# A change to a kernel

A Trainium2 kernel in Tile for eight cores. Each change is traced through the code before it is run; then its result is given, and at the end why.

## The inputs

From the reference program:

~~~python
kernel_name = 'mk_prb_d1_jaxref_r8_14e9fd'
_drawn_inputs = setup_float32
def setup_float32(seed: int=0):
    np.random.seed(seed)
    _w = jnp.asarray
    def _L0_attn_setup():
        import jax, jax.numpy as jnp
        import numpy as np
        B, T = (4, 256)
        D_MODEL = 128
        N_HEADS = 8
        HEAD_DIM = 32
        KV_LRANK = 64
        def _orthogonalize_per_head(w):
            chunks = w.reshape(N_HEADS, HEAD_DIM, D_MODEL)
            def ns(m):
                A = m @ m.T
                Bm = 1.5 * jnp.eye(HEAD_DIM, dtype=m.dtype) - 0.5 * A
                return Bm @ m
            return jax.vmap(ns)(chunks).reshape(w.shape)
        key = jax.random.key(0)
        ks = jax.random.split(key, 6)
        def lin(k, out_dim, in_dim):
            bound = 1.0 / np.sqrt(in_dim)
            return jax.random.uniform(k, (out_dim, in_dim), jnp.float32, -bound, bound)
        Wq = _orthogonalize_per_head(lin(ks[0], N_HEADS * HEAD_DIM, D_MODEL))
        return {'x': jax.random.normal(ks[1], (B, T, D_MODEL), jnp.float32), 'Wq': Wq, 'Wkv_down': lin(ks[2], KV_LRANK, D_MODEL), 'Wk_up': lin(ks[3], N_HEADS * HEAD_DIM, KV_LRANK), 'Wv_up': lin(ks[4], N_HEADS * HEAD_DIM, KV_LRANK), 'Wo': lin(ks[5], D_MODEL, N_HEADS * HEAD_DIM)}
    _L0_attn_in = _L0_attn_setup()
    def _L0_ffn_setup():
        import jax, jax.numpy as jnp
        import numpy as np
        TOP_K = 2
        key = jax.random.key(0)
        ks = jax.random.split(key, 5)
        B, T, D, F, E = (2, 256, 128, 512, 8)
        x = jax.random.normal(ks[0], (B, T, D), dtype=jnp.float32)
        router_w = jax.random.normal(ks[1], (D, E + 1), dtype=jnp.float32) * 0.02
        router_b = jax.random.normal(ks[2], (E + 1,), dtype=jnp.float32) * 0.02
        w1 = jax.random.normal(ks[3], (E, D, F), dtype=jnp.float32) * 0.02
        w2 = jax.random.normal(ks[4], (E, F, D), dtype=jnp.float32) * 0.02
        return {'x': x, 'router_w': router_w, 'router_b': router_b, 'w1': w1, 'w2': w2}
    _L0_ffn_in = _L0_ffn_setup()
    _d = {'L0_attn_x': _L0_attn_in['x'], 'L0_attn_Wq': _L0_attn_in['Wq'], 'L0_attn_Wkv_down': _L0_attn_in['Wkv_down'], 'L0_attn_Wk_up': _L0_attn_in['Wk_up'], 'L0_attn_Wv_up': _L0_attn_in['Wv_up'], 'L0_attn_Wo': _L0_attn_in['Wo'], 'L0_ffn_router_w': _L0_ffn_in['router_w'], 'L0_ffn_router_b': _L0_ffn_in['router_b'], 'L0_ffn_w1': _L0_ffn_in['w1'], 'L0_ffn_w2': _L0_ffn_in['w2']}
    _x0 = _d['L0_attn_x']
    _d['L0_attn_x'] = jax.random.normal(jax.random.fold_in(jax.random.key(0), 1), (4, 1024, 128), dtype=_x0.dtype)
    del _x0
    return _d
def setup_float32(seed=0):
    import zlib
    import numpy as np
    out = dict(_drawn_inputs(seed))
    spreads = {}
    factors = {'L0_attn_Wq': 7.567,
     'L0_attn_Wkv_down': 7.632,
     'L0_attn_Wk_up': 7.562,
     'L0_attn_Wv_up': 6.046,
     'L0_attn_Wo': 6.062,
     'L0_ffn_router_b': 36.296,
     'L0_ffn_w1': 45.68,
     'L0_ffn_w2': 41.517,
     'L0_ffn_router_w': 8.0}
    for name, (base, spread) in spreads.items():
        noise = np.random.default_rng([zlib.crc32(name.encode()), seed]).standard_normal(out[name].shape)
        drawn = base * np.exp(spread * noise) if base else spread * noise
        out[name] = jnp.asarray(drawn.astype(out[name].dtype))
    for name, factor in factors.items():
        out[name] = (out[name] * factor).astype(out[name].dtype)
    return out
def setup_inputs():
    return {k: jnp.asarray(v).astype(jnp.bfloat16) for k, v in setup_float32(0).items()}
~~~

## The kernel

This version passes the check below. Lines that stand in the diff are not repeated here, as marked.

~~~python
from concourse import mybir
import concourse.bass as bass
from concourse.masks import make_identity
dt = mybir.dt
AF = mybir.ActivationFunctionType
ALU = mybir.AluOpType
AX = mybir.AxisListType
F32, BF, FH = dt.float32, dt.bfloat16, dt.float16
SCALE = 32 ** -0.5
EULER = 2.718281828459045
def input_shard_spec():
    return {"L0_attn_x": (("core_a", "core_b"), None, None)}
def kernel(tc, ins, outs):
    nc = tc.nc
    out = outs[0]
    x = ins["L0_attn_x"]
    PE, ACT, DVE, POOL, SP = nc.tensor, nc.scalar, nc.vector, nc.gpsimd, nc.sync
# ... lines 18 to 297 stand in the diff
            cc.remote_dma_broadcast_einops(every[:], res[:].rearrange("p n d -> p (n d)"), remote_sem=recv, repeat="R p f -> S p R f")
            cc.wait_inc(recv, 16, acquire=[every[:]])
        SP.dma_start(out=out.rearrange("b (h p n) d -> p (b h) (n d)", h=2, p=128, n=4), in_=every[:])
~~~

## The check

Each version is built for the chip and then run in the instruction-level simulator with its race detector on. The run must end, and the outputs must be finite and agree with the reference within bounds. A version can fail by a data race, a semaphore race, a deadlock, NaN or inf, wrong values, a read of memory that it has not written, or a refusal by the build. The simulator fills memory that was never written with NaN and refuses most reads of bytes that still belong to an earlier tile. Tile gives a tile its slot at its first write; tiles of one tag take their slots in the order in which the code first writes them, while other ready work may be reordered; a deadlock over slots is found when the kernel is built. The race detector takes semaphore waits and drains, with what follows from them, as order. Queue order serves between TensorE's matmuls and transposes, except in the row-tile case below; on another engine it does not order a compute instruction's write after an earlier compute instruction's read, whatever the distance. It also counts as data races, when nothing orders them, two engines on one PSUM bank and 32-partition quadrant, reads included; two matmuls from different row tiles of one tiling mode into one bank and quadrant; and two Pool instructions in which different Q7 cores both read or both write the same 16 partitions, the cores being counted from each operand's start partition. A wait on an engine's compute instruction covers its earlier compute instructions. Most reads of SBUF or PSUM bytes last written under another tensor's name are refused, padding included.

## Change 1, to the kernel above

~~~diff
--- before.py
+++ after.py
@@ -18,280 +18,378 @@
     pid = nc.partition_id()
     half = pid % 2
     with tc.tile_pool(name="sb", bufs=1) as sb, \
-         tc.tile_pool(name="pp", bufs=6) as pp, \
-         tc.tile_pool(name="big", bufs=3, space=bass.MemoryType.PSUM) as big, \
+         tc.tile_pool(name="pp", bufs=16) as pp, \
+         tc.tile_pool(name="psE", bufs=2, space=bass.MemoryType.PSUM) as psE, \
+         tc.tile_pool(name="psS", bufs=3, space=bass.MemoryType.PSUM) as psS, \
          tc.tile_pool(name="one", bufs=1, space=bass.MemoryType.PSUM) as one:
-        def ps(shape, dtype, name):
-            return big.tile(shape, dtype, name=name, tag="big")
+        def pE(shape, dtype, name):
+            return psE.tile(shape, dtype, name=name, tag="E")
+        def pS(shape, dtype, name):
+            return psS.tile(shape, dtype, name=name, tag="S")
+        xv = x[0].rearrange("(h p n) d -> h p n d", h=2, p=128, n=4)
         x_all = sb.tile([128, 8, 128], BF, name="x_all")
-        xv = x[0].rearrange("(h p n) d -> p h n d", h=2, p=128, n=4)
-        SP.dma_start(out=x_all[:, 0:4, :], in_=xv[:, 0])
-        SP.dma_start(out=x_all[:, 4:8, :], in_=xv[:, 1])
-        wq_r = sb.tile([128, 2, 128], BF, name="wq_r")
-        ACT.dma_start(out=wq_r[:], in_=ins["L0_attn_Wq"].rearrange("(j p) d -> p j d", p=128))
-        wkd = sb.tile([64, 128], BF, name="wkd")
-        ACT.dma_start(out=wkd[:], in_=ins["L0_attn_Wkv_down"][:, :])
+        SP.dma_start(out=x_all[:, 0:4, :], in_=xv[bass.ds(half, 1)].rearrange("h p n d -> p (h n) d"))
         wku_r = sb.tile([128, 2, 64], BF, name="wku_r")
         ACT.dma_start(out=wku_r[:], in_=ins["L0_attn_Wk_up"].rearrange("(j p) d -> p j d", p=128))
         wvu_r = sb.tile([128, 2, 64], BF, name="wvu_r")
         ACT.dma_start(out=wvu_r[:], in_=ins["L0_attn_Wv_up"].rearrange("(j p) d -> p j d", p=128))
-        w1 = sb.tile([128, 8, 512], BF, name="w1")
-        w1v = ins["L0_ffn_w1"].rearrange("e d f -> d e f")
-        SP.dma_start(out=w1[:, 0:2, :], in_=w1v[:, 0:2])
+        SP.dma_start(out=x_all[:, 4:8, :], in_=xv[bass.ds(1 - half, 1)].rearrange("h p n d -> p (h n) d"))
+        wkd = sb.tile([64, 128], BF, name="wkd")
+        SP.dma_start(out=wkd[:], in_=ins["L0_attn_Wkv_down"][:, :])
+        wq_r = sb.tile([128, 2, 128], BF, name="wq_r")
+        SP.dma_start(out=wq_r[:], in_=ins["L0_attn_Wq"].rearrange("(j p) d -> p j d", p=128))
         rw = sb.tile([128, 9], BF, name="rw")
         SP.dma_start(out=rw[:], in_=ins["L0_ffn_router_w"][:, :])
         rb = sb.tile([1, 9], BF, name="rb")
         SP.dma_start(out=rb[:], in_=ins["L0_ffn_router_b"].rearrange("(a e) -> a e", a=1))
-        SP.dma_start(out=w1[:, 2:5, :], in_=w1v[:, 2:5])
-        SP.dma_start(out=w1[:, 5:8, :], in_=w1v[:, 5:8])
+        w1 = sb.tile([128, 8, 512], BF, name="w1")
+        w1v = ins["L0_ffn_w1"].rearrange("e d f -> d e f")
+        for e in range(0, 8, 2):
+            SP.dma_start(out=w1[:, e:e + 2, :], in_=w1v[:, e:e + 2])
+        wo_r = sb.tile([128, 256], BF, name="wo_r")
+        SP.dma_start(out=wo_r[:], in_=ins["L0_attn_Wo"][:, :])
         w2 = sb.tile([128, 8, 4, 128], BF, name="w2")
         w2v = ins["L0_ffn_w2"].rearrange("e (p c) d -> p e c d", c=4)
         SP.dma_start(out=w2[:, 0:4], in_=w2v[:, 0:4])
         SP.dma_start(out=w2[:, 4:8], in_=w2v[:, 4:8])
-        wo_r = sb.tile([128, 256], BF, name="wo_r")
-        SP.dma_start(out=wo_r[:], in_=ins["L0_attn_Wo"][:, :])
-        idb = sb.tile([128, 128], BF, name="idb")
-        make_identity(nc, idb[:])
-        idh = sb.tile([128, 128], FH, name="idh")
-        DVE.tensor_copy(idh[:], idb[:])
-        ones = sb.tile([128, 128], BF, name="ones")
-        POOL.memset(ones[:], 1.0)
-        wqT = sb.tile([128, 4, 128], FH, name="wqT")
-        POOL.memset(wqT[:], 0.0)
-        wkT = sb.tile([128, 4, 128], FH, name="wkT")
-        POOL.memset(wkT[:], 0.0)
-        kb = sb.tile([128, 1], F32, name="kb")
-        POOL.memset(kb[:], 0.0)
-        POOL.memset(kb[32:33, :], 1.0)
-        POOL.memset(kb[96:97, :], 1.0)
-        nm = sb.tile([128, 4, 4, 128], FH, name="nm")
-        POOL.memset(nm[:], 0.0)
-        ebase = sb.tile([128, 4, 9], F32, name="ebase")
-        POOL.memset(ebase[:], EULER)
-        mhalf = sb.tile([128, 8], F32, name="mhalf")
-        POOL.memset(mhalf[:], -0.5)
-        iot = sb.tile([128, 9], F32, name="iot")
-        POOL.iota(iot[:], [[1, 9]], base=0, channel_multiplier=0, allow_small_or_imprecise_dtypes=True)
-        ACT.preload_act_table(AF.Gelu)
-        t0 = ps([128, 256], BF, "t0")
-        for j in range(2):
-            PE.transpose(t0[:, j * 128:(j + 1) * 128], wq_r[:, j, :], idb[:])
-        ACT.activation(wqT[:].rearrange("d p (h w) -> d p h w", h=2)[:, :, :, 0:32],
-                       t0[:].rearrange("d (p h w) -> d p h w", p=4, h=2), AF.Copy, scale=SCALE)
-        t1 = ps([64, 512], BF, "t1")
-        for j in range(2):
-            PE.transpose(t1[:, j * 128:(j + 1) * 128], wku_r[:, j, :], idb[:])
-            PE.transpose(t1[:, 256 + j * 128:256 + (j + 1) * 128], wvu_r[:, j, :], idb[:])
-        wkvT = sb.tile([64, 512], BF, name="wkvT")
-        ACT.copy(wkvT[:], t1[:])
-        t2 = ps([128, 512], F32, "t2")
-        PE.matmul(t2[:], wkd[:], wkvT[:], start=True, stop=True)
-        ACT.copy(wkT[:].rearrange("d p (h w) -> d p h w", h=2)[:, :, :, 0:32],
-                 t2[:, 0:256].rearrange("d (p h w) -> d p h w", p=4, h=2))
-        wvT = sb.tile([128, 256], FH, name="wvT")
-        ACT.copy(wvT[:], t2[:, 256:512])
-        st = sb.tile([128, 8, 6], F32, name="st")
-        mv = sb.tile([128, 8, 2], F32, name="mv")
-        for n in range(8):
-            DVE.bn_stats(st[:, n, :], x_all[:, n, :])
-        for n in range(8):
-            DVE.bn_aggr(mv[:, n, :], st[:, n, :])
-        ve = sb.tile([128, 8], F32, name="ve")
-        DVE.tensor_scalar(ve[:], mv[:, :, 1], 1e-5, None, ALU.add)
-        rstd = sb.tile([128, 8], F32, name="rstd")
-        POOL.tensor_tensor(rstd[:], ve[:], mhalf[:], ALU.pow)
-        xn = sb.tile([128, 8, 128], FH, name="xn")
-        for n in range(8):
-            DVE.tensor_scalar(xn[:, n, :], x_all[:, n, :], mv[:, n, 0:1], rstd[:, n:n + 1], ALU.subtract, ALU.mult)
-        xnT = sb.tile([128, 1024], FH, name="xnT")
-        for g in range(2):
-            t3 = ps([128, 512], FH, "t3")
+        with tc.manual_schedule(engines={mybir.EngineType.PE, mybir.EngineType.Activation, mybir.EngineType.DVE, mybir.EngineType.Pool}):
+            wz = sb.tile([128, 512], BF, name="wz")
+            DVE.memset(wz[:], 0.0)
+            idb = sb.tile([128, 128], BF, name="idb")
+            make_identity(nc, idb[:])
+            ACT.preload_act_table_set("natural_log_exp_and_others")
+            epsb = sb.tile([128, 1], F32, name="epsb")
+            DVE.memset(epsb[:], 1e-5)
+            ones = sb.tile([128, 128], BF, name="ones")
+            POOL.memset(ones[:], 1.0)
+            wqT = sb.tile([128, 4, 128], FH, name="wqT")
+            DVE.memset(wqT[:], 0.0)
+            wkT = sb.tile([128, 4, 128], FH, name="wkT")
+            DVE.memset(wkT[:], 0.0)
+            idh = sb.tile([128, 128], FH, name="idh")
+            POOL.tensor_copy(idh[:], idb[:])
+            kb = sb.tile([128, 1], F32, name="kb")
+            POOL.memset(kb[:], 0.0)
+            POOL.memset(kb[32:33, :], 1.0)
+            POOL.memset(kb[96:97, :], 1.0)
+            iot = sb.tile([128, 9], F32, name="iot")
+            POOL.iota(iot[:], [[1, 9]], base=0, channel_multiplier=0, allow_small_or_imprecise_dtypes=True)
+            v = sb.tile([128, 8, 8, 33], FH, name="v")
+            POOL.memset(v[:, :, :, 32:33], 1.0)
+            nm = sb.tile([128, 4, 4, 128], FH, name="nm")
+            tw = pE([128, 1024], F32, "tw")
+            for i in range(9):
+                PE.matmul(tw[:, 0:512], wz[:, 0:128], wz[:], start=True, stop=True)
+            t1 = pS([64, 512], BF, "t1")
+            for j in range(2):
+                PE.transpose(t1[:, j * 128:(j + 1) * 128], wku_r[:, j, :], idb[:])
+                PE.transpose(t1[:, 256 + j * 128:256 + (j + 1) * 128], wvu_r[:, j, :], idb[:])
+            wkvT = sb.tile([64, 512], BF, name="wkvT")
+            ACT.copy(wkvT[:], t1[:])
+            st = sb.tile([128, 8, 6], F32, name="st")
+            mv = sb.tile([128, 8, 2], F32, name="mv")
+            rstd = sb.tile([128, 8], F32, name="rstd")
+            lv = sb.tile([128, 8], F32, name="lv")
+            nmr = sb.tile([128, 8], F32, name="nmr")
+            xn = sb.tile([128, 8, 128], FH, name="xn")
+            xnT = sb.tile([128, 1024], FH, name="xnT")
+            xq = xnT[:, 0:512]
+            def stats(g):
+                for n in range(4 * g, 4 * g + 4):
+                    DVE.bn_stats(st[:, n, :], x_all[:, n, :])
+            def aggr(g):
+                for n in range(4 * g, 4 * g + 4):
+                    DVE.bn_aggr(mv[:, n, :], st[:, n, :])
+            def root(g):
+                s_ = slice(4 * g, 4 * g + 4)
+                ACT.activation(lv[:, s_], mv[:, s_, 1], AF.Ln, bias=epsb[:])
+                ACT.activation(rstd[:, s_], lv[:, s_], AF.Exp, scale=-0.5)
+            def xn_dve(n):
+                DVE.tensor_scalar(xn[:, n, :], x_all[:, n, :], mv[:, n, 0:1], rstd[:, n:n + 1], ALU.subtract, ALU.mult)
+            def xn_act(n):
+                ACT.activation(xn[:, n, :], x_all[:, n, :], AF.Identity, bias=nmr[:, n:n + 1], scale=rstd[:, n:n + 1])
+            def mknmr(g):
+                s_ = slice(4 * g, 4 * g + 4)
+                DVE.scalar_tensor_tensor(nmr[:, s_], mv[:, s_, 0], -1.0, rstd[:, s_], ALU.mult, ALU.mult)
+            def xpose(g):
+                t3 = pS([128, 512], FH, "t3")
+                for n in range(4):
+                    PE.transpose(t3[:, n * 128:(n + 1) * 128], xn[:, g * 4 + n, :], idh[:])
+                DVE.tensor_copy(xnT[:, g * 512:(g + 1) * 512], t3[:])
+            stats(0)
+            aggr(0)
+            root(0)
+            t4 = pS([128, 512], BF, "t4")
             for n in range(4):
-                PE.transpose(t3[:, n * 128:(n + 1) * 128], xn[:, g * 4 + n, :], idh[:])
-            (DVE.tensor_copy if g == 0 else ACT.copy)(xnT[:, g * 512:(g + 1) * 512], t3[:])
-        xq = sb.tile([128, 512], FH, name="xq")
-        DVE.tensor_copy(xq[:], xnT[:, bass.ds(half * 512, 512)])
-        qT, kT = [], []
-        v = sb.tile([128, 8, 256], FH, name="v")
-        def proj_qk(p):
-            tq = ps([128, 512], F32, "tq")
-            PE.matmul(tq[:], wqT[:, p, :], xq[:], start=True, stop=True)
-            q = sb.tile([128, 512], FH, name=f"qT{p}")
-            DVE.tensor_copy(q[:], tq[:])
-            qT.append(q)
-            tk = ps([128, 1024], F32, "tk")
-            for c in range(2):
-                PE.matmul(tk[:, c * 512:(c + 1) * 512], wkT[:, p, :], xnT[:, c * 512:(c + 1) * 512], start=True, stop=True)
-            k = sb.tile([128, 1024], FH, name=f"kT{p}")
-            if p == 0:
-                ACT.activation(k[:], tk[:], AF.Identity, bias=kb[:])
-            else:
-                DVE.tensor_scalar(k[:], tk[:], kb[:], None, ALU.add)
-            kT.append(k)
-        def proj_v(g):
-            tv = ps([128, 4, 256], F32, "tv")
+                PE.transpose(t4[:, n * 128:(n + 1) * 128], x_all[:, n, :], idb[:])
+            xrT = sb.tile([128, 512], BF, name="xrT")
+            DVE.tensor_copy(xrT[:], t4[:])
+            stats(1)
+            t0 = pE([128, 256], BF, "t0")
+            for j in range(2):
+                PE.transpose(t0[:, j * 128:(j + 1) * 128], wq_r[:, j, :], idb[:])
+            t2 = pS([128, 512], F32, "t2")
+            PE.matmul(t2[:], wkd[:], wkvT[:], start=True, stop=True)
+            t5 = pS([128, 6, 16], F32, "t5")
             for n in range(4):
-                PE.matmul(tv[:, n, :], xnT[:, (4 * g + n) * 128:(4 * g + n + 1) * 128], wvT[:], start=True, stop=True)
-            DVE.tensor_copy(v[:, 4 * g:4 * g + 4, :], tv[:])
-        hT = sb.tile([128, 8, 4, 512], BF, name="hT")
-        def ffn1(e, c2):
-            th = ps([128, 2, 512], F32, "th")
-            for i in range(2):
-                c = c2 * 2 + i
-                PE.matmul(th[:, i, :], w1[:, e, :].rearrange("d (p c) -> d c p", c=4)[:, c, :], xq[:], start=True, stop=True)
-            ACT.activation(hT[:, e, 2 * c2:2 * c2 + 2, :], th[:], AF.Gelu)
-        mx = sb.tile([128, 4, 2, 4, 2], F32, name="mx")
-        qA = {}
-        def smax(p, n, c):
-            tS = ps([128, 2, 512], F32, "tS")
-            for h in range(2):
-                PE.matmul(tS[:, h, :], qT[p][64 * h:64 * h + 64, n * 128:(n + 1) * 128],
-                          kT[p][64 * h:64 * h + 64, c * 512:(c + 1) * 512], start=True, stop=True)
-            DVE.tensor_reduce(mx[:, p, c, n, :], tS[:], AX.X, ALU.max, negate=True)
-        def fin_max(p):
-            DVE.tensor_tensor(nm[:, p].rearrange("q n (a b) -> q n a b", a=2)[:, :, :, 32], mx[:, p, 0], mx[:, p, 1], ALU.min)
-            tm = ps([128, 512], FH, "tm")
+                PE.matmul(t5[:, n, 0:9], xrT[:, n * 128:(n + 1) * 128], rw[:], start=True, stop=True)
+            PE.matmul(t5[:, 4, 0:9], ones[:], rw[:], start=True, stop=True)
+            PE.matmul(t5[:, 5, 0:9], ones[0:1, :], rb[:], start=True, stop=True)
+            mknmr(0)
+            xn_act(1)
+            xn_dve(0)
+            xn_dve(2)
+            xn_dve(3)
+            ACT.activation(wqT[:].rearrange("d p (h w) -> d p h w", h=2)[:, :, :, 0:32],
+                           t0[:].rearrange("d (p h w) -> d p h w", p=4, h=2), AF.Copy, scale=SCALE)
+            ACT.copy(wkT[:].rearrange("d p (h w) -> d p h w", h=2)[:, :, :, 0:32],
+                     t2[:, 0:256].rearrange("d (p h w) -> d p h w", p=4, h=2))
+            wvT = sb.tile([128, 256], FH, name="wvT")
+            aggr(1)
+            root(1)
+            lg = sb.tile([128, 6, 9], F32, name="lg")
+            DVE.tensor_copy(lg[:], t5[:, :, 0:9])
+            xpose(0)
+            qT, kT, qA, Pt, avt = {}, {}, {}, {}, {}
+            hT = sb.tile([128, 8, 4, 512], BF, name="hT")
+            mx = sb.tile([128, 4, 2, 4, 2], F32, name="mx")
+            woT = sb.tile([64, 4, 128], FH, name="woT")
+            G = sb.tile([128, 8, 512], BF, name="G")
+            def proj_q(p):
+                tq = pS([128, 512], F32, "tq")
+                PE.matmul(tq[:], wqT[:, p, :], xq, start=True, stop=True)
+                qT[p] = sb.tile([128, 512], FH, name=f"qT{p}")
+                DVE.tensor_copy(qT[p][:], tq[:])
+            def proj_k(p, c):
+                if c == 0:
+                    kT[p] = sb.tile([128, 1024], FH, name=f"kT{p}")
+                tk = pS([128, 512], F32, "tk")
+                PE.matmul(tk[:], wkT[:, p, :], xnT[:, c * 512:(c + 1) * 512], start=True, stop=True)
+                ACT.activation(kT[p][:, c * 512:(c + 1) * 512], tk[:], AF.Identity, bias=kb[:])
+            def proj_kk(p):
+                kT[p] = sb.tile([128, 1024], FH, name=f"kT{p}")
+                tk = pE([128, 1024], F32, "tk")
+                for c in range(2):
+                    PE.matmul(tk[:, c * 512:(c + 1) * 512], wkT[:, p, :], xnT[:, c * 512:(c + 1) * 512], start=True, stop=True)
+                ACT.activation(kT[p][:], tk[:], AF.Identity, bias=kb[:])
+            def proj_v(g):
+                tv = pE([128, 4, 256], F32, "tv")
+                for n in range(4):
+                    PE.matmul(tv[:, n, :], xnT[:, (4 * g + n) * 128:(4 * g + n + 1) * 128], wvT[:], start=True, stop=True)
+                ACT.copy(v[:, 4 * g:4 * g + 4, :, 0:32], tv[:].rearrange("k n (h w) -> k n h w", w=32))
+            def ffn1(e, c2):
+                th = pE([128, 2, 512], F32, "th")
+                for i in range(2):
+                    c = c2 * 2 + i
+                    PE.matmul(th[:, i, :], w1[:, e, :].rearrange("d (p c) -> d c p", c=4)[:, c, :], xq, start=True, stop=True)
+                ACT.activation(hT[:, e, 2 * c2:2 * c2 + 2, :], th[:], AF.Gelu)
+            def smax(p, n, c):
+                tS = [pS([128, 512], F32, "tS") for _ in range(2)]
+                for h in range(2):
+                    PE.matmul(tS[h][:], qT[p][64 * h:64 * h + 64, n * 128:(n + 1) * 128],
+                              kT[p][64 * h:64 * h + 64, c * 512:(c + 1) * 512], start=True, stop=True)
+                for h in range(2):
+                    DVE.tensor_reduce(mx[:, p, c, n, h:h + 1], tS[h][:], AX.X, ALU.max, negate=True)
+            def fin_max(p):
+                DVE.tensor_tensor(nm[:, p].rearrange("q n (a b) -> q n a b", a=2)[:, :, :, 32], mx[:, p, 0], mx[:, p, 1], ALU.min)
+                tm = pS([128, 512], F32, "tm")
+                PE.matmul(tm[:], wqT[:, p, :], xq, start=True, stop=False, skip_group_check=True)
+                for n in range(4):
+                    PE.matmul(tm[:, n * 128:(n + 1) * 128], nm[:, p, n, :], idh[:], start=False, stop=True, skip_group_check=True)
+                qA[p] = sb.tile([128, 512], FH, name=f"qA{p}")
+                DVE.tensor_copy(qA[p][:], tm[:])
+            acc = one.tile([128, 4, 128], F32, name="acc")
+            first = [True]
+            def acc_mm(n, lhsT, rhs, stop=False):
+                PE.matmul(acc[:, n, :], lhsT, rhs, start=first[0], stop=stop, skip_group_check=True)
+                first[0] = False
+            def expu(p, kt):
+                tE = pE([128, 2, 512], F32, "tE")
+                for h in range(2):
+                    PE.matmul(tE[:, h, :], kT[p][64 * h:64 * h + 64, kt * 128:(kt + 1) * 128],
+                              qA[p][64 * h:64 * h + 64, :], start=True, stop=True)
+                P = pp.tile([128, 2, 512], BF, name="P")
+                ACT.activation(P[:], tE[:], AF.Exp)
+                Pt[p, kt] = P
+            def avmm(p, kt):
+                if kt == 0:
+                    avt[p] = pS([128, 4, 2, 33], F32, "av")
+                P = Pt[p, kt]
+                for n in range(4):
+                    for h in range(2):
+                        PE.matmul(avt[p][:, n, h, :], P[:, h, n * 128:(n + 1) * 128], v[:, kt, 2 * p + h, :],
+                                  start=(kt == 0 and n == 0 and h == 0), stop=(kt == 7), skip_group_check=True)
+            at_ = {}
+            def norm1(p):
+                a = avt[p]
+                R = sb.tile([128, 4, 2], F32, name=f"R{p}")
+                DVE.reciprocal(R[:], a[:, :, :, 32])
+                at = sb.tile([128, 4, 2, 32], FH, name=f"at{p}")
+                DVE.tensor_tensor(at[:], a[:, :, :, 0:32], R[:].unsqueeze(3).to_broadcast([128, 4, 2, 32]), ALU.mult)
+                at_[p] = at
+            def norm2(p):
+                tt = pS([64, 512], FH, "tt")
+                for n in range(4):
+                    PE.transpose(tt[:, n * 128:(n + 1) * 128], at_[p][:, n].rearrange("q h w -> q (h w)"), idh[:])
+                aT = sb.tile([64, 512], FH, name=f"aT{p}")
+                DVE.tensor_copy(aT[:], tt[:])
+                at_[p] = aT
+            def norm3(p):
+                for n in range(4):
+                    acc_mm(n, at_[p][:, n * 128:(n + 1) * 128], woT[:, p, :], stop=(p == 3))
+            def ffn2(i):
+                e, c = divmod(i, 4)
+                for n in range(4):
+                    acc_mm(n, hT[:, e, c, n * 128:(n + 1) * 128], w2[:, e, c, :])
+            proj_k(0, 0)
+            proj_q(0)
+            b49 = [128, 4, 9]
+            T49 = lambda nm_: sb.tile(b49, F32, name=nm_)
+            lo, l1, l2, l3, u, ex, g1, g2, g = [T49(q) for q in ("lo", "l1", "l2", "l3", "u", "ex", "g1", "g2", "g")]
+            POOL.tensor_tensor(l1[:], lg[:, 4:5, :].to_broadcast(b49), mv[:, 0:4, 0:1].to_broadcast(b49), ALU.mult)
+            POOL.tensor_tensor(l2[:], lg[:, 0:4, :], l1[:], ALU.subtract)
+            POOL.tensor_tensor(l3[:], l2[:], rstd[:, 0:4].unsqueeze(2).to_broadcast(b49), ALU.mult)
+            POOL.tensor_tensor(lo[:], l3[:], lg[:, 5:6, :].to_broadcast(b49), ALU.add)
+            m8 = sb.tile([128, 4, 8], F32, name="m8")
+            i8 = sb.tile([128, 4, 8], dt.uint32, name="i8")
+            i8f = sb.tile([128, 4, 2], F32, name="i8f")
+            zs = sb.tile([128, 4], F32, name="zs")
             for n in range(4):
-                PE.transpose(tm[:, n * 128:(n + 1) * 128], nm[:, p, n, :], idh[:])
-            a = sb.tile([128, 512], FH, name=f"qA{p}")
-            DVE.tensor_tensor(a[:], tm[:], qT[p][:], ALU.add)
-            qA[p] = a
-        acc = one.tile([128, 4, 128], F32, name="acc")
-        first = [True]
-        def acc_mm(n, lhsT, rhs, stop=False):
-            PE.matmul(acc[:, n, :], lhsT, rhs, start=first[0], stop=stop, skip_group_check=True)
-            first[0] = False
-        av = one.tile([128, 512], F32, name="av")
-        pend = {}
-        def expu(p, kt):
-            tE = ps([128, 2, 512], F32, "tE")
-            for h in range(2):
-                PE.matmul(tE[:, h, :], kT[p][64 * h:64 * h + 64, kt * 128:(kt + 1) * 128],
-                          qA[p][64 * h:64 * h + 64, :], start=True, stop=True)
-            P = pp.tile([128, 2, 512], BF, name="P")
-            ACT.activation(P[:], tE[:], AF.Exp)
-            for h in range(2):
-                PE.matmul(av[32 * h:32 * h + 32, :], ones[:, 0:32], P[:, h, :], start=kt == 0, stop=kt == 7, skip_group_check=True)
-            for h in range(2):
-                PE.matmul(av[64 + 32 * h:96 + 32 * h, :], v[:, kt, 64 * p + 32 * h:64 * p + 32 * h + 32], P[:, h, :],
-                          start=kt == 0, stop=kt == 7, skip_group_check=True)
-        woT = sb.tile([128, 4, 128], BF, name="woT")
-        R = sb.tile([128, 512], F32, name="R")
-        def norm(p):
-            DVE.reciprocal(R[64:128, :], av[0:64, :])
-            a = pp.tile([128, 512], BF, name="aT")
-            DVE.tensor_tensor(a[64:128, :], av[64:128, :], R[64:128, :], ALU.mult)
+                DVE.max(m8[:, n, :], lo[:, n, :])
+            POOL.tensor_tensor(u[:], lo[:], m8[:, :, 0:1].to_broadcast(b49), ALU.subtract)
+            ACT.activation(ex[:], u[:], AF.Exp)
+            ACT.preload_act_table(AF.Gelu)
             for n in range(4):
-                acc_mm(n, a[64:128, n * 128:(n + 1) * 128], woT[64:128, p, :], stop=(p == 3))
-        proj_qk(0)
-        ffn1(0, 0)
-        smax(0, 0, 0)
-        ffn1(0, 1)
-        smax(0, 0, 1)
-        t4 = ps([128, 1024], BF, "t4")
-        for n in range(8):
-            PE.transpose(t4[:, n * 128:(n + 1) * 128], x_all[:, n, :], idb[:])
-        xrT = sb.tile([128, 512], BF, name="xrT")
-        DVE.tensor_copy(xrT[:], t4[:, bass.ds(half * 512, 512)])
-        t5 = ps([128, 6, 16], F32, "t5")
-        for n in range(4):
-            PE.matmul(t5[:, n, 0:9], xrT[:, n * 128:(n + 1) * 128], rw[:], start=True, stop=True)
-        PE.matmul(t5[:, 4, 0:9], ones[:], rw[:], start=True, stop=True)
-        PE.matmul(t5[:, 5, 0:9], ones[0:1, :], rb[:], start=True, stop=True)
-        lg = sb.tile([128, 6, 9], F32, name="lg")
-        DVE.tensor_copy(lg[:], t5[:, :, 0:9])
-        mq = sb.tile([128, 4, 2], F32, name="mq")
-        DVE.tensor_scalar(mq[:, :, 0], mv[:, bass.ds(half * 4, 4), 0], -1.0, None, ALU.mult)
-        DVE.tensor_copy(mq[:, :, 1], rstd[:, bass.ds(half * 4, 4)])
-        lo = sb.tile([128, 4, 9], F32, name="lo")
-        for n in range(4):
-            DVE.scalar_tensor_tensor(lo[:, n, :], lg[:, 4, :], mq[:, n, 0:1], lg[:, n, :], ALU.mult, ALU.add)
-        for n in range(4):
-            DVE.scalar_tensor_tensor(lo[:, n, :], lo[:, n, :], mq[:, n, 1:2], lg[:, 5, :], ALU.mult, ALU.add)
-        lm = sb.tile([128, 4], F32, name="lm")
-        DVE.tensor_reduce(lm[:], lo[:], AX.X, ALU.max)
-        DVE.tensor_tensor(lo[:], lo[:], lm[:].unsqueeze(2).to_broadcast([128, 4, 9]), ALU.subtract)
-        pe_ = sb.tile([128, 4, 9], F32, name="pe_")
-        POOL.tensor_tensor(pe_[:], ebase[:], lo[:], ALU.pow)
-        psum_ = sb.tile([128, 4], F32, name="psum_")
-        DVE.tensor_reduce(psum_[:], pe_[:], AX.X, ALU.add)
-        DVE.reciprocal(psum_[:], psum_[:])
-        m8 = sb.tile([128, 4, 8], F32, name="m8")
-        i8 = sb.tile([128, 4, 8], dt.uint32, name="i8")
-        for n in range(4):
-            DVE.max(m8[:, n, :], lo[:, n, :])
-            DVE.max_index(i8[:, n, :], m8[:, n, :], lo[:, n, :])
-        i8f = sb.tile([128, 4, 2], F32, name="i8f")
-        DVE.tensor_copy(i8f[:], i8[:, :, 0:2])
-        g = sb.tile([128, 4, 9], F32, name="g")
-        g2 = sb.tile([128, 4, 9], F32, name="g2")
-        ib = iot[:].unsqueeze(1).to_broadcast([128, 4, 9])
-        DVE.tensor_tensor(g[:], ib, i8f[:, :, 0:1].to_broadcast([128, 4, 9]), ALU.is_equal)
-        DVE.tensor_tensor(g2[:], ib, i8f[:, :, 1:2].to_broadcast([128, 4, 9]), ALU.is_equal)
-        DVE.tensor_tensor(g[:], g[:], g2[:], ALU.add)
-        DVE.tensor_tensor(g[:], g[:], pe_[:], ALU.mult)
-        DVE.tensor_tensor(g[:], g[:], psum_[:].unsqueeze(2).to_broadcast([128, 4, 9]), ALU.mult)
-        gb = sb.tile([128, 4, 8], BF, name="gb")
-        DVE.tensor_copy(gb[:], g[:, :, 0:8])
-        t6 = ps([8, 512], BF, "t6")
-        for n in range(4):
-            PE.transpose(t6[:, n * 128:(n + 1) * 128], gb[:, n, :], idb[:])
-        gT = sb.tile([8, 512], BF, name="gT")
-        DVE.tensor_copy(gT[:], t6[:])
-        gdram = nc.dram_tensor("gdram", [8, 512], BF)
-        SP.dma_start(out=gdram[:, :], in_=gT[:])
-        G = sb.tile([128, 8, 512], BF, name="G")
-        SP.dma_start(out=G[:], in_=gdram[:, :].flatten().rearrange("(a n) -> a n", a=1).to_broadcast([128, 4096]).rearrange("p (e t) -> p e t", e=8))
-        base = sb.tile([128, 4, 128], F32, name="base")
-        xqt = sb.tile([128, 4, 128], BF, name="xqt")
-        xnq = sb.tile([128, 4, 128], FH, name="xnq")
-        POOL.tensor_copy(xqt[:], x_all[:, bass.ds(half * 4, 4), :])
-        POOL.tensor_copy(xnq[:], xn[:, bass.ds(half * 4, 4), :])
-        POOL.tensor_tensor(base[:], xnq[:], g[:, :, 8:9].to_broadcast([128, 4, 128]), ALU.mult)
-        POOL.tensor_tensor(base[:], base[:], xqt[:], ALU.add)
-        def gate(e):
-            for c in range(4):
-                POOL.tensor_tensor(hT[:, e, c, :], hT[:, e, c, :], G[:, e, :], ALU.mult)
-        def ffn2(e):
-            for c in range(4):
-                for n in range(4):
-                    acc_mm(n, hT[:, e, c, n * 128:(n + 1) * 128], w2[:, e, c, :])
-        t7 = ps([128, 512], BF, "t7")
-        for p in range(4):
-            PE.transpose(t7[64:128, p * 128:(p + 1) * 128], wo_r[:, 64 * p:64 * p + 64], idb[:])
-        DVE.tensor_copy(woT[64:128].rearrange("a p d -> a (p d)"), t7[64:128, :])
-        units = [(p, n, c) for p in range(4) for n in range(4) for c in range(2)]
-        fu = [(e, c2) for e in range(8) for c2 in range(2)]
-        ui = 2
-        def next_max():
-            nonlocal ui
-            if ui >= 32:
-                return
-            if ui // 8 == len(qT):
-                proj_qk(ui // 8)
-            smax(*units[ui])
-            ui += 1
-            if ui % 8 == 0:
-                fin_max(ui // 8 - 1)
-        gate(0)
-        for fi in range(2, 16):
-            ffn1(*fu[fi])
-            if fi % 2 == 1:
-                gate(fu[fi][0])
-            next_max()
-        proj_v(0)
-        proj_v(1)
-        fe = 0
-        for p in range(4):
-            for kt in range(8):
-                next_max()
-                expu(p, kt)
-                if kt % 4 == 3 and fe < 8:
-                    ffn2(fe)
-                    fe += 1
-            norm(p)
-        res = sb.tile([128, 4, 128], BF, name="res")
-        DVE.tensor_tensor(res[:], acc[:], base[:], ALU.add)
+                DVE.max_index(i8[:, n, :], m8[:, n, :], lo[:, n, :])
+            xn_dve(4)
+            xn_dve(5)
+            xn_dve(6)
+            xn_dve(7)
+            smax(0, 0, 0)
+            xpose(1)
+            proj_k(0, 1)
+            ffn1(0, 0)
+            DVE.tensor_copy(i8f[:], i8[:, :, 0:2])
+            ib = iot[:].unsqueeze(1).to_broadcast(b49)
+            DVE.tensor_reduce(zs[:], ex[:], AX.X, ALU.add)
+            DVE.tensor_tensor(g1[:], ib, i8f[:, :, 0:1].to_broadcast(b49), ALU.is_equal)
+            DVE.tensor_tensor(g2[:], ib, i8f[:, :, 1:2].to_broadcast(b49), ALU.is_equal)
+            DVE.reciprocal(zs[:], zs[:])
+            POOL.tensor_tensor(g1[:], g1[:], g2[:], ALU.add)
+            POOL.tensor_tensor(g1[:], ex[:], g1[:], ALU.mult)
+            POOL.tensor_tensor(g[:], g1[:], zs[:].unsqueeze(2).to_broadcast(b49), ALU.mult)
+            gb = sb.tile([128, 4, 8], BF, name="gb")
+            POOL.tensor_copy(gb[:], g[:, :, 0:8])
+            POOL.memset(nm[:, 0], 0.0)
+            POOL.memset(nm[:, 1:4], 0.0)
+            smax(0, 1, 0)
+            ACT.copy(wvT[:], t2[:, 256:512])
+            def gates():
+                t6 = pS([8, 512], BF, "t6")
+                for n in range(4):
+                    PE.transpose(t6[:, n * 128:(n + 1) * 128], gb[:, n, :], idb[:])
+                gT = sb.tile([8, 512], BF, name="gT")
+                DVE.tensor_copy(gT[:], t6[:])
+                gdram = nc.dram_tensor("gdram", [8, 512], BF)
+                SP.dma_start(out=gdram[:, :], in_=gT[:])
+                SP.dma_start(out=G[:], in_=gdram[:, :].flatten().rearrange("(a n) -> a n", a=1).to_broadcast([128, 4096]).rearrange("p (e t) -> p e t", e=8))
+            def wout():
+                t7 = pS([64, 512], BF, "t7")
+                for p in range(4):
+                    PE.transpose(t7[:, p * 128:(p + 1) * 128], wo_r[:, 64 * p:64 * p + 64], idb[:])
+                DVE.tensor_copy(woT[:].rearrange("a p d -> a (p d)"), t7[:])
+            alane = [("g", e, c2) for e in range(8) for c2 in range(2)][1:] + [("x", p, kt) for p in range(4) for kt in range(8)]
+            alane.insert(2, ("k", 1))
+            alane.insert(7, ("k", 2))
+            alane.insert(10, ("v", 0))
+            alane.insert(12, ("v", 1))
+            alane.insert(16, ("k", 3))
+            dlane = [(0, n, 0) for n in range(2, 4)] + [(0, n, 1) for n in range(4)]
+            for p in range(1, 4):
+                dlane += [(p, n, c) for n in range(4) for c in range(2)]
+            tA, tD = 0.0, 0.0
+            ai, di = 0, 0
+            gated = set()
+            av_todo = []
+            f2 = 0
+            step = 0
+            sdone = {0: 2, 1: 0, 2: 0, 3: 0}
+            fin = {}
+            def filler():
+                nonlocal f2, tD
+                if av_todo:
+                    av_todo.pop(0)()
+            while ai < len(alane) or di < len(dlane):
+                can_a = ai < len(alane)
+                if can_a and alane[ai][0] == "x" and alane[ai][1] not in fin:
+                    can_a = False
+                if can_a and alane[ai][0] == "x":
+                    tA = max(tA, fin[alane[ai][1]] + 1.0)
+                if can_a and (tA <= tD or di >= len(dlane)):
+                    it = alane[ai]
+                    ai += 1
+                    if it[0] == "g":
+                        ffn1(it[1], it[2])
+                        tA += 0.93
+                        if it[2] == 1:
+                            e = it[1]
+                            for c2 in range(2):
+                                POOL.tensor_tensor(hT[:, e, 2 * c2:2 * c2 + 2, :], hT[:, e, 2 * c2:2 * c2 + 2, :],
+                                                   G[:, e, :].unsqueeze(1).to_broadcast([128, 2, 512]), ALU.mult)
+                    elif it[0] == "k":
+                        proj_kk(it[1])
+                        tA += 1.0
+                    elif it[0] == "v":
+                        proj_v(it[1])
+                        tA += 0.95
+                    else:
+                        _, p, kt = it
+                        expu(p, kt)
+                        tA += 0.93
+                        if p == 3:
+                            if kt > 0:
+                                avmm(p, kt - 1)
+                        elif kt == 7:
+                            av_todo += [lambda p=p, i=i: (avmm(p, 2 * i), avmm(p, 2 * i + 1)) for i in range(4)]
+                            av_todo += [lambda p=p: norm1(p), lambda p=p: norm2(p), lambda p=p: norm3(p)]
+                        if f2 < 32 and (p > 0 or kt > 3):
+                            ffn2(f2)
+                            f2 += 1
+                        filler()
+                else:
+                    p, n, c = dlane[di]
+                    if p not in qT:
+                        proj_q(p)
+                        tD += 0.6
+                    smax(p, n, c)
+                    tD += 1.2
+                    di += 1
+                    sdone[p] += 1
+                    if sdone[p] == 8:
+                        fin_max(p)
+                        tD += 0.8
+                        fin[p] = tD
+                    if di == 1:
+                        gates()
+                        tD += 0.4
+                    if di == 6:
+                        wout()
+                        tD += 0.4
+                    filler()
+            while av_todo:
+                filler()
+            while f2 < 32:
+                ffn2(f2)
+                f2 += 1
+            avmm(3, 7)
+            norm1(3)
+            norm2(3)
+            norm3(3)
+            base = sb.tile([128, 4, 128], F32, name="base")
+            POOL.tensor_tensor(base[:], xn[:, 0:4], g[:, :, 8:9].to_broadcast([128, 4, 128]), ALU.mult)
+            POOL.tensor_tensor(base[:], base[:], x_all[:, 0:4], ALU.add)
+            res = sb.tile([128, 4, 128], BF, name="res")
+            DVE.tensor_tensor(res[:], acc[:], base[:], ALU.add)
         every = sb.tile([128, 8, 512], BF, name="every")
         with tc.collective(replica_groups=[list(range(8))], shared_outs=[every[:]], sems=1) as cc:
             (recv,) = cc.sems
~~~

### Trace

1. The hunk, in order.
 - Pools: `pp` goes from 6 to 16 buffers. `big` is replaced by `psE` (2 buffers, tag E) and `psS` (3 buffers, tag S); `one` now holds only `acc`.
 - Loads: `x_all` takes the core's own half first, through `bass.ds(half, 1)` and `bass.ds(1 - half, 1)`. The weight loads are reordered.
 - Everything up to `res` sits inside `tc.manual_schedule` for PE, Activation, DVE and Pool.
 - Setup: `rstd` by Ln and Exp, `v` as [128, 8, 8, 33] with a ones column, `xq` as a view of `xnT`, nine warm-up matmuls on `tw`.
 - Attention: `smax` uses two S tiles, `fin_max` accumulates in PSUM, `avmm` collects sums in column 32, and `norm` splits in three.
 - Router: most arithmetic moves to Pool. `gates()` and `wout()` become functions.
 - Driver: a `while` loop with lanes `alane` and `dlane` and modelled times `tA`, `tD`.

2. PSUM space. An E tile such as `[128, 1024]` F32 is 4096 B, two banks; two buffers make four banks. An S tile is at most 2048 B, one bank; three make three. `av` is 4*2*33*4 = 1056 B. `acc` is 2048 B, one bank. The sum is 4 + 3 + 1 = 8, all of PSUM and no more.

3. Does the held `t2` starve the S slots? It is read by the late `ACT.copy(wvT[:], t2[:, 256:512])`, after `smax(0, 1, 0)`. The first S tiles are t1, t4, t2, with t5 taking t1's slot once `wkvT` is copied. After that t3, tk, tq and the pairs of `tS` need at most two slots at once, and t5, t4 and t3 free theirs by DVE copies that come earlier in DVE order. With slots taken from a free pool the two remaining ones rotate, so no cycle appears. `av` likewise leaves two slots for an `smax` pair. At p = 3 `avt[2]` and `avt[3]` can overlap, but every `smax` is then done, since `fin[3]` gates the exps, and one slot serves `tt`.

4. Accumulation flags. In `avmm` only `kt == 0 and n == 0 and h == 0` has `start`. The Trainium skill's PSUM page says such a matmul clears the bits of the whole bank over the quadrants it writes. M is 128, so all four quadrants are cleared, and the other column groups overwrite first and then add. `fin_max` starts on all 512 columns and then adds four transposes through `idh`; rows 32 and 96 of q are zero from `wqT`, so the bias row holds the negated maximum. `acc` uses one `first` flag on the same principle.

5. Row tiles. The two `smax` matmuls contract partitions 0-63 and 64-127. They write separate S tiles, hence separate banks. `tE[:, h, :]` also gives each h its own bank. `norm3` always contracts partitions 0-63, so no second 64-row tile enters `acc`.

6. Token order. Own tokens are columns 0:512 of `xnT`, so `xq`, `base` and the router use indices 0:4. Keys and values share one permuted order, to which softmax is indifferent.

7. Operand legality. `DVE.tensor_tensor(at[:], a[:, :, :, 0:32], R...)` has one PSUM input and one SBUF input, within the one-PSUM-input rule. The Pool operations read only SBUF, such as `lg`, `mv`, `rstd`, `ex`, `hT`, `G`. `xv[bass.ds(half, 1)].rearrange("h p n d -> p (h n) d")` merges a dimension of size 1 with n; the Trainium skill does not say how the builder treats it, so nothing is concluded.

8. Driver, first trip. Question: is every tile that a lane reads written by an earlier call? The list is `[("g", e, c2) ...][1:] + ...`, so `alane[0]` is `("g", 0, 1)`, because (0, 0) was dropped in favour of the explicit `ffn1(0, 0)`. The first insert is at index 2 and leaves index 0 alone. At entry `tA = tD = 0.0`, and the test `can_a and (tA <= tD or ...)` is 0.0 <= 0.0, true. The A branch goes first.

9. That trip runs `ffn1(0, 1)`, sets tA to 0.93, and finds `it[2] == 1`. It then issues, for c2 of 0 and 1, `POOL.tensor_tensor(hT[:, e, 2 * c2:2 * c2 + 2, :], ..., G[:, e, :].unsqueeze(1).to_broadcast([128, 2, 512]), ALU.mult)` with e = 0. `hT[:, 0]` is complete, from `ffn1(0, 0)` and `ffn1(0, 1)`.

10. Who has written `G` by then? Its only writer is `SP.dma_start(out=G[:], ...)` inside `gates()`. That function is defined above the loop but called only at `if di == 1: gates()`, in the D branch, which has not run. No memset touches `G`. `filler()` pops `av_todo`, which is empty. So both Pool multiplies for expert 0 read `G[:, 0, :]` before any write of `G` in the code's order.

11. Could the scheduler put the DMA first? Dependencies follow the order of tracing: a read traced before a write makes the write wait for the read, not the reverse. Pool is also held in order by the manual schedule. The before version called `gate(0)` after the load of `G`, so this guard is lost in the move.

12. Second trip: tA = 0.93 > tD = 0, so the D branch runs `smax(0, 2, 0)`, di becomes 1, `gates()` runs, and tD becomes 1.6. From expert 1 on the gates read a written `G`. Only expert 0 is hit.

13. Remaining lane checks. `proj_kk(1)` is `alane[2]`, called at tA = 1.86, while `dlane` reaches p = 1 at di = 6, tD about 8.8. `proj_kk(2)` is at index 7 and `proj_kk(3)` at 16, ahead of di = 14 and 22. `kT` is therefore present for each `smax`. The x items come after all g, k and v items, so `v` and `hT` exist for `avmm` and `ffn2`.

14. Weighing. The slot, bank and flag questions close. The read of `G` for expert 0 ahead of its only writer is fixed by the Python order and holds on every schedule. The bytes of `G` were not written under that name, so the read is refused or yields NaN; the first thing met is the unwritten read itself. Forecast: failure by reading memory never written.

Verdict before the run: it reads memory that it has not written, or goes out of bounds (chance of passing: 4 in 100).

### Result

The version read memory that it had not written, or went out of bounds.

~~~text
concourse.bass_interp.WorkerFailure: Worker process crashed during simulation: 1 (exit code 1), 2 (exit code 1), 3 (exit code 1), 4 (exit code 1), 5 (exit code 1), 6 (exit code 1), 7 (exit code 1), 8 (exit code 1)
Worker 1 raised RuntimeError: Attempt to read data for sbuf tensor G_252 (id: 41) accessed memory that's uninitialized
(The other workers' errors are in this exception's `raised`, and on stderr.)
~~~

## Trying a fix

Steps 8 to 10 hold: the first trip multiplies expert 0 by `G[:, 0, :]` before `gates()` issues its load. `G_252` (id 41), named by Worker 1, is that tile. The repair must put the whole load ahead of every gate multiply, without changing the lanes.

~~~diff
--- before.py
+++ after.py
@@ -308,5 +308,6 @@
             for p in range(1, 4):
                 dlane += [(p, n, c) for n in range(4) for c in range(2)]
-            tA, tD = 0.0, 0.0
+            gates()
+            tA, tD = 0.0, 0.4
             ai, di = 0, 0
             gated = set()
@@ -370,7 +371,4 @@
                         tD += 0.8
                         fin[p] = tD
-                    if di == 1:
-                        gates()
-                        tD += 0.4
                     if di == 6:
                         wout()
~~~

`gb` is traced before the loop, so `gates()` can write all of `G` before any multiply. Starting tD at 0.4 keeps the first trip in the A lane and gives 1.6 after the second, so the lane order is unchanged. `t6` takes one S slot after the `tS` pair and after the copy that releases `t2`; no waiting cycle appears. The remaining risk is a race or a wrong value that the early stop hid. Chance of passing: 82 in 100.

The patched version passed the check.

The run confirms that `G` is written before its first reader and that no second fault showed in the check; the patched version was not run on a chip. The patch cures the fault. It gives up an overlap: the `t6` transposes, which wait for `gb`, now precede `ffn1(0, 1)` and `smax(0, 2, 0)` in TensorE's order. Issuing expert 0's two multiplies only after the call in the D lane would also put the load first. The two hunks were run only together.

## Why change 1 failed

The deciding rule is the check's: memory that was never written may as a rule not be read. Dependencies follow the traced order, so a DMA traced later cannot serve an earlier read. Before the change, straight-line code kept the load of `G` ahead of `gate(0)`.

A chip would be harmed too (not run): nothing puts the gates into `G` before those multiplies, so `hT[:, 0]` would be scaled by whatever SBUF held, and `ffn2` would add it into `acc`.

The trace in hindsight. The trace's forecast was right, and steps 8 to 10 decided it. Step 4 is only loosely worded in "adds four transposes through `idh`": `fin_max` issues `PE.matmul(..., start=False, ...)`, plain matmuls against the identity, which yield the transposed blocks and accumulate; the Trainium skill's PSUM page says a PE transpose of 2-byte elements never does. The numbers hold on recount: eight banks, tD 1.6 after the second trip, tA 1.86 at `proj_kk(1)`, tD 8.8 at di = 6. Step 3 rested partly on slot rotation and step 7 left the `xv` rearrange open; the patched version passed with those lines unchanged, which settles both for the check.

To carry over. When straight-line code becomes a driver loop with lanes, follow the trips from the initial counters, the first one above all, and check that each buffer filled by a call in one lane is written before the other lane first reads it.
